# A change to a kernel

A Trainium2 kernel in raw Bass. Each change is traced through the code before it is run; then its result is given, and at the end why.

## The inputs

From the reference program:

~~~python
kernel_name = 'mk_decoder_postln_d1_seqx_r8_e9cbe8'
~~~

The reference program's inputs, by name, type and shape:

~~~text
x: float32 [8, 128, 128]
ctx_1024: float32 [8, 128, 128]
L0_attn_qkv_w: float32 [384, 128]
L0_attn_qkv_b: float32 [384]
L0_attn_proj_w: float32 [128, 128]
L0_attn_proj_b: float32 [128]
L0_attn_rel_emb: float32 [16, 199, 8]
L0_xattn_wq: float32 [128, 128]
L0_xattn_wk: float32 [128, 128]
L0_xattn_wv: float32 [128, 128]
L0_xattn_wo: float32 [128, 128]
L0_ffn_router_w: float32 [64, 128]
L0_ffn_correction_bias: float32 [64]
L0_ffn_up_w: float32 [64, 128, 64]
L0_ffn_down_w: float32 [64, 64, 128]
L0_ffn_shared_up_w: float32 [128, 256]
L0_ffn_shared_down_w: float32 [256, 128]
~~~

## The kernel

This version passes the check below. Parts that the changes do not touch are left out, as marked.

~~~python
from contextlib import ExitStack
import concourse.bass as bass
from concourse import mybir
F32 = mybir.dt.float32
BF16 = mybir.dt.bfloat16
F16 = mybir.dt.float16
F32R = mybir.dt.float32r
ALU = mybir.AluOpType
ACT = mybir.ActivationFunctionType
AX = mybir.AxisListType
NB, L, D = 8, 128, 128
H, HD = 16, 8
NG, GH = 4, 4
MAX_REL = 100
NREL = 2 * MAX_REL - 1
REL0 = L - MAX_REL
NEG = 1.0e8
CAUSAL = -1.0e30
SCALE = float(HD) ** -0.5
EPS = 1e-5
TINY = 1e-18
E, TOPK, EG, TOPG = 64, 8, 8, 4
ES = E // EG
IM = 64
NPAIR = E // 2
NSH = 2
ROUTE_SCALE = 2.5
HB = 4
HT = HB * L
NV = HD + 1
NU = NB * NG
STAGES = 2 * NU
LT = 2
LV = LT + 1
MOE0 = STAGES + 1
CH = NPAIR + NSH
ROOTS, ROOT_RING = 2, 5
ROOT_SETS = NPAIR // ROOTS
EARLY = ROOTS
LD = 4
STEPS = MOE0 + 2 * CH + LD
R = LD + 1
PARTS = 15
GATHERED, BACK, TURN, PROJ, LOG, NORM, TOKENS, USE = 6, 8, 9, 10, 11, 12, 13, 14
LAST_TOKENS = NG * (2 * NB - 1) + TOKENS + 2
BATCHES = [(range(0, 2), 1.9), (range(2, 4), 2.7), (range(4, 6), 1.4), (range(6, 8), 1.4)]
# ... lines 47 to 49 left out
PART_AT = (0, 0, 0, 1, 1, 1, 1, 2, 2, 3, 3, 3, 4, 4, 5)
def part_step(q, part):
    if q < 2:
        return ROUTE0[q] + PART_AT[part]
    return ROUTE0[q] + int(min(part, PARTS - 2) / BATCHES[q][1]) + (part == PARTS - 1)
ROOTS_AT = [part_step(q, PARTS - 1) for q in range(len(BATCHES))]
CT = [ROOTS_AT[1] + 1, ROOTS_AT[3] + 3]
def at_step(s, offset):
    B, rest = divmod(s - offset, NG)
    return B if rest == 0 and 0 <= B < 2 * NB else None
REPS = 4
ROWS = REPS * HD
RING = 3
REST2 = 2 * NB
BS, BX, BP, BO, BM, BN = (1, 4, 0), 2, (3, 7), 5, 6, 7
BH = (0, 1, 3, 4)
PREP_BANKS = [0, 1, 2, 3, 4, 6, 7]
WARM, HELD = 6, 2
TASKS = (["w_self", "x0", "x1", "q0", "q1", "rel", "k0", "k1", "v0", "v1", "w_cross", "ctx0", "ctx1",
          "vc0", "vc1", "w_router"]
         + [f"bias{n}" for n in range(L // 4)]
         + ["kc0", "kc1"])
def by_vector(task):
    if task.startswith("bias"):
        i = 4 * int(task[4:])
        return i < REL0 or i >= MAX_REL
    return task in ("w_self", "rel", "v0", "v1")
def out_count(task, vector):
    return sum(by_vector(t) == vector for t in TASKS[:TASKS.index(task) + 1])
def piece(n):
    size = 2 * E * IM // NB
    return n // (NB // 2), slice(n % (NB // 2) * size, (n % (NB // 2) + 1) * size)
def expert_weights(w_parts, way, c):
    per_piece = 2 * NPAIR // NB
    cols = slice(c % per_piece * 128, (c % per_piece + 1) * 128)
    return [w_parts[:, way * NB // 2 + c // per_piece, part, cols] for part in range(2)]
def h_bank(k):
    return (0, 1)[k % 2] if k < NSH + EARLY else BH[k % len(BH)]
def early_bank(c):
    return (3, 4)[c % 2]
def loads_of(n):
    return n // ROOT_RING + 1 - (n % ROOT_RING < EARLY // ROOTS)
def units_before(sets):
    f, m = sets // ROOT_SETS, sets % ROOT_SETS
    return f * CH + (NSH + m * ROOTS if m else 0)
def probs_by_vector(U):
    return U % 4 != 3 if U < NU else U % 4 == 0 and U < STAGES - 3 * NG
def shifted_by_vector(U):
    return NU <= U < NU + 4 * NG and U % 2 == 1
def head_of(g, h4):
    return 4 * h4 + g
def probs_copied(U):
    v = probs_by_vector(U)
    return v, sum(probs_by_vector(n) == v for n in range(U + 1))
def decoder_layer(nc, x, ctx_in, qkv_w, qkv_b, proj_w, proj_b, rel_emb, wq, wk, wv, wo,
                  router_w, corr, up_w, down_w, sh_up, sh_down, out):
    with ExitStack() as ctx:
        def sb(name, shape, dt=F32):
            return ctx.enter_context(nc.sbuf_tensor(name, shape, dt))
        def sem(name):
            return ctx.enter_context(nc.semaphore(name))
        ps = [ctx.enter_context(nc.psum_tensor(f"bank{n}", [128, 512], F32)) for n in range(8)]
        with ExitStack() as first:
            def sb1(name, shape, dt=F32):
                return first.enter_context(nc.sbuf_tensor(name, shape, dt))
# ... lines 115 to 126 left out
        with ExitStack() as second:
            def sb2(name, shape, dt=F32):
                return second.enter_context(nc.sbuf_tensor(name, shape, dt))
# ... lines 130 to 145 left out
        ident = sb("ident", [128, 128])
# ... lines 147 to 151 left out
        x_tok = sb("x_tok", [128, NB, D])
        ctx_tok = sb("ctx_tok", [128, NB, D])
        rw_raw = sb("rw_raw", [E, D])
        rel_raw = sb("rel_raw", [128, 2, D])
        rel_perm = sb("rel_perm", [128, 2, D])
        qkvb_raw = sb("qkvb_raw", [2, D])
        qkvb_perm = sb("qkvb_perm", [2, D])
        qkvb_col = sb("qkvb_col", [128, 2])
        kb_col = sb("kb_col", [128, 1])
# ... lines 161 to 164 left out
        w_t = sb("w_t", [128, 4, D])
        wc_t = sb("wc_t", [128, 4, D])
        rw_t = sb("rw_t", [128, E])
        rel_t = sb("rel_t", [128, 2 * L])
        x_t = sb("x_t", [128, NB * L])
# ... lines 170 to 177 left out
        q_dram, qc_dram = (nc.dram_tensor(f"{n}_dram", (2, D, NB * L), F32, kind="Internal").ap() for n in ("q", "qc"))
        k_dram, kc_dram = (nc.dram_tensor(f"{n}_dram", (REPS, D, NB * L), F32, kind="Internal").ap() for n in ("k", "kc"))
# ... lines 180 to 215 left out
        root_dram = nc.dram_tensor("root_dram", (E, NB * L), F32, kind="Internal").ap()
        y_t = sb("y_t", [128, HT])
        y_res = sb("y_res", [128, HB, D])
        y_stats = sb("y_stats", [128, HB, 6])
        y_mom = sb("y_mom", [128, HB, 2])
        y_ln = sb("y_ln", [128, HB])
        y_rstd = sb("y_rstd", [128, HB])
        y_out = ctx_tok
        loads = ["x0", "x1", "w", "w2", "rel", "rel2", "qkvb", "vb", "pb", "ctx", "c0", "c1", "c2", "c3", "rw", "corr",
                 "sup", "sdn", "piece0", "piece1"]
        ld = {n: sem(f"ld_{n}") for n in loads}
        ident_made = sem("ident_made")
        masks_made = sem("masks_made")
        consts_made = sem("consts_made")
        pads_made = sem("pads_made")
# ... lines 231 to 236 left out
        zeroed = sem("zeroed")
# ... lines 238 to 247 left out
        task_done = sem("task_done")
        scores_ready = sem("scores_ready")
# ... lines 250 to 268 left out
        out_v = sem("out_v")
        heads_made = sem("heads_made")
        rel_ordered = sem("rel_ordered")
# ... lines 272 to 303 left out
        out_a = sem("out_a")
# ... lines 305 to 319 left out
        def pos_rows(n):
            return pos[:, :, 4 * n:4 * n + 4].rearrange("p (b h) i -> p h b i", h=H)
        def bank_of(task):
            return ps[PREP_BANKS[TASKS.index(task) % len(PREP_BANKS)]]
        def first_root_tiles(q):
            seqs = BATCHES[q][0]
            if q < 2:
                at = slice(seqs[0] % HB, seqs[0] % HB + len(seqs))
                return root0[:, at, :], root_inv[:, at, :]
            at = 2 * len(seqs) * E * (q - 2)
            return tuple(ps[BX][:, at + n * len(seqs) * E:at + (n + 1) * len(seqs) * E]
                         .rearrange("p (n e) -> p n e", e=E) for n in range(2))
        def routing_tiles(q):
            seqs = BATCHES[q][0]
            size = len(seqs)
            at = slice(seqs[0] % HB, seqs[0] % HB + size)
            if q < 2:
                return (r_one[:, at, :], score[:, at, :], weight[:, at, :], erep[:, at, :], root_inv[:, at, :],
                        gtop[:, at, :], grep[:, at, :], gkeep[:, at, :], wsum[:, at])
            bank, small = ps[BN], 3 * size * E
            wide = [bank[:, n * size * E:(n + 1) * size * E].rearrange("p (n e) -> p n e", e=E) for n in range(3)]
            narrow = [bank[:, small + a * size:small + (a + n) * size].rearrange("p (n e) -> p n e", e=n)
                      for a, n in ((0, 8), (8, 16), (24, EG))]
            return (wide[0], wide[1], wide[2], wide[0], wide[0], *narrow, bank[:, small + 32 * size:small + 33 * size])
        @block.sync
        def _(sp):
            sp.dma_start(w_raw[:, 0:3, :], qkv_w.rearrange("(c r) d -> r c d", r=128)).then_inc(ld["w"], 16)
            sp.dma_start(w_raw[:, 3, :], proj_w).then_inc(ld["w2"], 16)
            for f in range(2):
                sp.dma_start(x_tok[:, f * HB:(f + 1) * HB, :],
                             x[f * HB:(f + 1) * HB].rearrange("b i d -> i b d")).then_inc(ld[f"x{f}"], 16)
            sp.dma_start(qkvb_raw[:, :], qkv_b[0:2 * D].rearrange("(c r) -> c r", r=128)).then_inc(ld["qkvb"], 16)
            rel_v = rel_emb.rearrange("h m d -> m h d")
            sp.dma_start(rel_raw[:, 0, :].rearrange("m (h d) -> m h d", h=H), rel_v[0:128]).then_inc(ld["rel"], 16)
            sp.dma_start(rel_raw[:, 1, :].rearrange("m (h d) -> m h d", h=H),
                         rel_v[NREL - 128:NREL]).then_inc(ld["rel2"], 16)
            sp.dma_start(ctx_tok[:, :, :], ctx_in.rearrange("b i d -> i b d")).then_inc(ld["ctx"], 16)
            sp.dma_start(vb_row[:, :], qkv_b[2 * D:3 * D].partition_broadcast(128)).then_inc(ld["vb"], 16)
            for n, w in enumerate((wq, wk, wv, wo)):
                sp.dma_start(wc_raw[:, n, :], w).then_inc(ld[f"c{n}"], 16)
            sp.dma_start(pb_row[:, :], proj_b.partition_broadcast(128)).then_inc(ld["pb"], 16)
            sp.dma_start(rw_raw[:, :], router_w).then_inc(ld["rw"], 16)
            sp.dma_start(corr_row[:, :], corr.partition_broadcast(128)).then_inc(ld["corr"], 16)
            sp.dma_start(shared[:, 0, :], sh_up).then_inc(ld["sup"], 16)
            sp.dma_start(shared[:, 1, :].rearrange("p (c d) -> p c d", c=NSH),
                         sh_down.rearrange("(c i) d -> i c d", c=NSH)).then_inc(ld["sdn"], 16)
            def keep(store, parts, what, cols, kept):
                for part in parts:
                    sp.dma_start(store[part, :, cols], what[:, cols]).then_inc(kept, 16)
            def gather(B):
                b, r = B % NB, B % RING
                cols = slice(b * L, (b + 1) * L)
                if B >= RING:
                    sp.wait_ge(scores_ready, NG * (B - RING + 1))
                queries, keys = (q_dram, k_dram) if B < NB else (qc_dram, kc_dram)
                for rep in range(2):
# ... lines 376 to 382 left out
            def load_piece(n):
                if n >= 2:
                    sp.wait_ge(w_split, n - 1)
                way, cols = piece(n)
                if way == 0:
                    sp.dma_start(incoming[:, n % 2, :].rearrange("p (e i) -> p e i", i=IM),
                                 up_w[cols.start // IM:cols.stop // IM].rearrange("e d i -> d e i"))\
                        .then_inc(ld[f"piece{n % 2}"], 16)
                else:
                    sp.dma_start(incoming[:, n % 2, :].rearrange("p (c d) -> p c d", d=D),
                                 down_w.rearrange("(c e) i d -> (e i) c d", e=2)[:, cols.start // D:cols.stop // D])\
                        .then_inc(ld[f"piece{n % 2}"], 16)
# ... lines 395 to 404 left out
            sp.wait_ge(k_kept, 16 * REPS)
            sp.wait_ge(zeroed, 2)
            gather(0)
            gather(1)
            sp.wait_ge(zeroed, 3)
            gather(2)
            load_piece(0)
# ... lines 412 to 449 left out
            def store(first, size):
                sp.dma_start(out[first:first + size].rearrange("b i d -> i b d"),
                             y_out[:, first:first + size, :]).then_inc(stored, 16)
# ... lines 453 to 459 left out
        def _(pool):
            chain = [0]
            def link(ins):
                chain[0] += 1
                ins.then_inc(pool_chain, 1)
                pool.wait_ge(pool_chain, chain[0])
# ... lines 466 to 510 left out
            for B in range(NB + 1):
                if B < NB:
                    pool.wait_ge(ld[f"piece{B % 2}"], 16 * (B // 2 + 1))
                    if B < 2:
                        pool.wait_ge(scores_ready, NG * (B + 1))
                    else:
                        pool.wait_ge(x_norm, B)
# ... lines 518 to 531 left out
            def tokens_low(b):
                cols = slice(b * L, (b + 1) * L)
                pool.wait_ge(xt_out, NB + b + 1)
                if b < HB:
                    link(nc.gpsimd.tensor_copy(x2_hi[:, cols], x2_t[:, cols]))
                nc.gpsimd.tensor_tensor(x2_lo[:, cols], x2_t[:, cols], x2_hi[:, cols],
                                        ALU.subtract).then_inc(x2_split, 1)
            def route_share(q):
# ... lines 540 to 542 left out
                pool.wait_ge(logit_exp, seqs[-1] + 1)
                pool.wait_ge(ld["corr"], 16)
                nc.gpsimd.tensor_scalar(r_one[:, at, :], r_exp[:, at, :], 1.0, None, ALU.add).then_inc(one_made, 1)
                pool.wait_ge(sig_made, q + 1)
# ... lines 547 to 551 left out
                nc.gpsimd.tensor_tensor(masked[:, at, :].rearrange("p n (g e) -> p (n g) e", g=EG),
                                        biased[:, at, :].rearrange("p n (g e) -> p (n g) e", g=EG),
                                        gkeep[:, at, :].rearrange("p n g -> p (n g)").unsqueeze(2)
                                        .broadcast_to([128, size * EG, ES]), ALU.mult).then_inc(masked_made, 1)
                pool.wait_ge(chosen_made, q + 1)
                nc.gpsimd.tensor_tensor(weight[:, at, :], score[:, at, :], chosen[:, at, :], ALU.mult)\
# ... lines 558 to 585 left out
        def _(pe):
            def start(task):
                n = TASKS.index(task)
                if n >= len(PREP_BANKS):
                    before = TASKS[n - len(PREP_BANKS)]
                    v = by_vector(before)
                    pe.wait_ge(out_v if v else out_a, out_count(before, v))
            def transposes(task, blocks, rows=128):
                start(task)
                for n, src in enumerate(blocks):
                    cols = src.shape[0]
                    last = nc.tensor.transpose(bank_of(task)[:, n * 128:n * 128 + cols], src, ident[0:cols, 0:cols])
                last.then_inc(task_done, 1)
            def project(task, w, src, half):
                start(task)
                nc.tensor.matmul(bank_of(task)[:, :], w, src[:, half * HT:(half + 1) * HT],
                                 start=True, stop=True).then_inc(task_done, 1)
            def values(task, w, src, half):
                start(task)
                for n in range(HB):
                    b = half * HB + n
                    last = nc.tensor.matmul(bank_of(task)[:, n * D:(n + 1) * D], src[:, b * L:(b + 1) * L], w,
                                            start=True, stop=True)
                last.then_inc(task_done, 1)
            pe.wait_ge(idle_made, 1)
            def keep_busy(times):
                for n in range(times):
                    nc.tensor.matmul(ps[PREP_BANKS[-1]][:, 0:128], y_t[:, 0:128], y_t[:, 128:256],
                                     start=True, stop=True)
            keep_busy(WARM)
            pe.wait_ge(ident_made, 1)
            pe.wait_ge(ld["w"], 16)
            pe.wait_ge(ld["w2"], 16)
            transposes("w_self", [w_raw[:, n, :] for n in range(4)])
            keep_busy(1)
            pe.wait_ge(ld["x0"], 16)
            transposes("x0", [x_tok[:, b, :] for b in range(HB)])
            keep_busy(1)
            pe.wait_ge(ld["x1"], 16)
            transposes("x1", [x_tok[:, b, :] for b in range(HB, NB)])
            pe.wait_ge(out_v, out_count("w_self", True))
            pe.wait_ge(out_a, out_count("x0", False))
            project("q0", w_t[:, 0, :], x_t, 0)
            pe.wait_ge(bias_ordered, 1)
            nc.tensor.transpose(ps[5][:, 0:2], qkvb_perm[:, :], ident[0:2, 0:2]).then_inc(bias_col, 1)
            pe.wait_ge(out_a, out_count("x1", False))
            project("q1", w_t[:, 0, :], x_t, 1)
            pe.wait_ge(rel_ordered, 1)
            transposes("rel", [rel_perm[:, 0, :], rel_perm[:, 1, :]])
            project("k0", w_t[:, 1, :], x_t, 0)
            project("k1", w_t[:, 1, :], x_t, 1)
            values("v0", w_t[:, 2, :], x_t, 0)
            values("v1", w_t[:, 2, :], x_t, 1)
            for n in range(4):
                pe.wait_ge(ld[f"c{n}"], 16)
            transposes("w_cross", [wc_raw[:, n, :] for n in range(4)])
            pe.wait_ge(ld["ctx"], 16)
            transposes("ctx0", [ctx_tok[:, b, :] for b in range(HB)])
            transposes("ctx1", [ctx_tok[:, b, :] for b in range(HB, NB)])
            pe.wait_ge(out_a, out_count("ctx1", False))
            values("vc0", wc_t[:, 2, :], ctx_t, 0)
            values("vc1", wc_t[:, 2, :], ctx_t, 1)
            pe.wait_ge(ld["rw"], 16)
            transposes("w_router", [rw_raw[:, :]])
            pe.wait_ge(out_v, out_count("rel", True))
            for n in range(L // 4):
                start(f"bias{n}")
# ... lines 653 to 661 left out
            project("kc1", wc_t[:, 1, :], ctx_t, 1)
            pe.wait_ge(out_v, sum(by_vector(t) for t in TASKS))
            pe.wait_ge(out_a, sum(not by_vector(t) for t in TASKS) - 2)
            pe.wait_ge(bank_zero, 1)
            pe.wait_ge(consts_made, 1)
            pe.wait_ge(pads_made, 4)
            def product(bank, w, act, first, last, low=None):
                for n, (a, b) in enumerate(((0, 0), (1, 0), (0, 1))):
                    if n == 2 and low is not None:
                        pe.wait_ge(lo_ready, low)
                    ins = nc.tensor.matmul(bank, w[a], act[b], start=(first and n == 0), stop=(last and n == 2),
                                           skip_group_check=True)
                return ins
            def scores(U):
                B, g = U // NG, U % NG
                b, r, bank = B % NB, B % RING, ps[BS[U % 3]]
                if U == 2:
                    pe.wait_ge(out_a, sum(not by_vector(t) for t in TASKS))
                if U >= 3:
                    pe.wait_ge(exp_done, U - 2)
                if g == 0:
                    pe.wait_ge(stack_here[r], 16 * (2 + GH) * (B // RING + 1))
                if U < NU:
                    for h4 in range(GH):
# ... lines 686 to 693 left out
                nc.tensor.matmul(bank[:, :], q_stk[r][:, g, :], k_bd[r][:, g].rearrange("p h j -> p (h j)"),
                                 start=False, stop=True, skip_group_check=True).then_inc(scores_ready, 1)
            def wait_probs(U):
                v, n = probs_copied(U)
                pe.wait_ge(pt_out_v if v else pt_out_a, n)
            def transpose_probs(U):
                pe.wait_ge(exp_done, U + 1)
                if U >= 2:
                    wait_probs(U - 2)
                for h4 in range(GH):
                    last = nc.tensor.transpose(ps[BP[U % 2]][:, h4 * L:(h4 + 1) * L],
                                               probs[:, U % 3, h4 * L:(h4 + 1) * L], ident[:, :])
                last.then_inc(probst_ready, 1)
            def values_of(U):
                B, g = U // NG, U % NG
                wait_probs(U)
                if g == 0 and B >= 1:
                    pe.wait_ge(ot_out, B)
                for h4 in range(GH):
                    last = nc.tensor.matmul(ps[BO][32 * h4:32 * h4 + NV, g * L:(g + 1) * L],
                                            v_aug[:, B // NB, B % NB, head_of(g, h4), :],
                                            probs_t[:, U % 3, h4 * L:(h4 + 1) * L], start=True, stop=True)
                last.then_inc(pv_done, 1)
            def read_tokens(B):
                pe.wait_ge(qc_out, B + 1) if B < NB else pe.wait_ge(logit_exp, B - NB + 1)
            def back(B):
                pe.wait_ge(ot_out, B + 1)
                if B >= 1:
                    pe.wait_ge(on_ready, B)
                if B >= 2:
                    read_tokens(B - 2)
                for g in range(NG):
                    last = nc.tensor.transpose(ps[BM][:, g * 128:(g + 1) * 128], o_t[:, B % 2, g * 128:(g + 1) * 128],
                                               ident[:, :])
                last.then_inc(back_ready, 1)
            def turn_outputs(B):
                pe.wait_ge(on_ready, B + 1)
                if B >= 1:
                    pe.wait_ge(mom_ready, B)
                nc.tensor.transpose(ps[BX][:, 0:128], o_norm[:, B % 2, :], ident[:, :]).then_inc(ont_ready, 1)
            def output_projection(B):
                pe.wait_ge(ont_out, B + 1)
                w = w_t[:, 3, :] if B < NB else wc_t[:, 3, :]
                nc.tensor.matmul(ps[BX][:, 0:D], on_t[:, B % 2, :], w, start=True, stop=True)\
                    .then_inc(proj_ready, 1)
            def turn_tokens(B):
                pe.wait_ge(x_norm, B + 1)
                src = (x1_tok if B < NB else x2_tok)[:, B % NB, :]
                pe.wait_ge(on_ready, min(B + 2, 2 * NB))
                nc.tensor.transpose(ps[BM][:, 0:D], src, ident[:, :]).then_inc(xt_ready, 1)
            def use_tokens(B):
                b = B % NB
                pe.wait_ge(xt_out, B + 1)
                if B < NB:
                    nc.tensor.matmul(ps[BM][:, 0:L], wc_t[:, 0, :], x1_t[:, b % 2, :], start=True, stop=True)\
                        .then_inc(q_ready, 1)
                else:
                    nc.tensor.matmul(ps[BM][:, 0:E], x2_t[:, b * L:(b + 1) * L], rw_t[:, :],
                                     start=True, stop=True).then_inc(logit_ready, 1)
            def hold_clock():
                pe.wait_ge(exp_done, STAGES - 2)
                for n in range(HELD):
                    nc.tensor.matmul(ps[4][:, :].rearrange("p (h j) -> p h j", h=GH), identb[:, :],
                                     causal[:, :].unsqueeze(1).broadcast_to([128, GH, L]), start=True, stop=True)
            def turn_weights(f):
                pe.wait_ge((root_made, root_ready)[f], 2)
                for n in range(HB):
                    last = nc.tensor.transpose(ps[(4, BN)[f]][0:E, n * L:(n + 1) * L], root[:, n, :], ident[:, :])
                last.then_inc(ct_ready, 1)
# ... lines 763 to 782 left out
            def spread_root(c):
                if c == 0:
                    wait_probs(STAGES - 1)
                    pe.wait_ge(ct_out, 1)
                    pe.wait_ge(consts_made, 5)
                if c >= 2:
                    pe.wait_ge(root_copied, c - 1)
                nc.tensor.matmul(ps[early_bank(c)][:, :],
                                 pick[:, c, :], root_t[:, 0:HT], start=True, stop=True).then_inc(root_spread, 1)
            def expert_down(k):
                f, c = k // CH, k % CH - NSH
# ... lines 794 to 804 left out
            def turn_y(f):
                pe.wait_ge(y_out_t, f + 1)
                pe.wait_ge(on_ready, 2 * NB)
                read_tokens(2 * NB - 1)
                for n in range(HB):
                    last = nc.tensor.transpose(ps[BM][:, n * D:(n + 1) * D], y_t[:, n * L:(n + 1) * L], ident[:, :])
                last.then_inc(yback_ready, 1)
# ... lines 812 to 876 left out
        def _(act):
            chain = [0]
            def link(ins):
                chain[0] += 1
                ins.then_inc(a_chain, 1)
                act.wait_ge(a_chain, chain[0])
            act.preload_act_table_set("natural_log_exp_and_others")
            def done(task):
                act.wait_ge(task_done, TASKS.index(task) + 1)
                return bank_of(task)[:, :]
            act.wait_ge(ident_made, 1)
            for keys in (k_bd0, k_bd1):
                nc.scalar.mul(keys[:, :, :, :].rearrange("p g h j -> p (g h) j"),
                              ident[:, :].unsqueeze(1).broadcast_to([128, NG * GH, L]), 0.0).then_inc(zeroed, 1)
            nc.scalar.copy(x_t[:, 0:HT], done("x0")).then_inc(out_a, 1)
            nc.scalar.copy(x_t[:, HT:], done("x1")).then_inc(out_a, 1)
            act.wait_ge(bias_col, 1)
            link(nc.scalar.copy(qkvb_col[:, :], ps[5][:, 0:2]))
            nc.scalar.activation(q_t[:, 0:HT], done("q0"), ACT.Identity, bias=qkvb_col[:, 0:1]).then_inc(out_a, 1)
            nc.scalar.activation(q_t[:, HT:], done("q1"), ACT.Identity, bias=qkvb_col[:, 0:1]).then_inc(out_a, 1)
            link(nc.scalar.mul(kb_col[:, :], qkvb_col[:, 1:2], SCALE))
            for f in range(2):
                nc.scalar.activation(k_t[:, f * HT:(f + 1) * HT], done(f"k{f}"), ACT.Identity, bias=kb_col[:, :],
                                     scale=SCALE).then_inc(out_a, 1)
            for c in range(2):
                nc.scalar.copy(wc_t[:, c, :].rearrange("p (d h) -> p h d", h=H),
                               done("w_cross")[:, c * D:(c + 1) * D].rearrange("p (h d) -> p h d", h=H))
            nc.scalar.copy(wc_t[:, 2:4, :].rearrange("p c d -> p (c d)"), done("w_cross")[:, 2 * D:4 * D])\
                .then_inc(out_a, 1)
            nc.scalar.copy(ctx_t[:, 0:HT], done("ctx0")).then_inc(out_a, 1)
            nc.scalar.copy(ctx_t[:, HT:], done("ctx1")).then_inc(out_a, 1)
            for f in range(2):
                nc.scalar.copy(v_aug[:, 1, f * HB:(f + 1) * HB, :, 0:HD].rearrange("p b h d -> p (b h) d"),
                               done(f"vc{f}").rearrange("p (n d) -> p n d", d=HD)).then_inc(out_a, 1)
            nc.scalar.copy(rw_t[:, :], done("w_router")[:, 0:E]).then_inc(out_a, 1)
            act.wait_ge(out_a, out_count("k1", False))
            nc.scalar.copy(q_hi[:, :].bitcast(F32R), q_t[:, :]).then_inc(q_high, 1)
            nc.scalar.copy(k_hi[:, :].bitcast(F32R), k_t[:, :]).then_inc(k_high, 1)
            for n in range(L // 4):
                if not by_vector(f"bias{n}"):
                    nc.scalar.copy(pos_rows(n), done(f"bias{n}").rearrange("p (i h b) -> p h b i", i=4, h=H))\
                        .then_inc(out_a, 1)
            act.wait_ge(k_kept, 16 * REPS)
            nc.scalar.mul(kc_t[:, 0:HT], done("kc0"), SCALE).then_inc(out_a, 1)
            nc.scalar.mul(kc_t[:, HT:], done("kc1"), SCALE).then_inc(out_a, 1)
            act.wait_ge(consts_made, 4)
            def exps(U):
                act.wait_ge(max_ready, U + 1)
                if shifted_by_vector(U):
                    nc.scalar.activation(probs[:, U % 3, :], probs[:, U % 3, :], ACT.Exp).then_inc(exp_done, 1)
                    return
                if U >= 3:
                    act.wait_ge(probst_ready, U - 2)
                for h4 in range(GH):
                    last = nc.scalar.activation(probs[:, U % 3, h4 * L:(h4 + 1) * L],
                                                ps[BS[U % 3]][:, h4 * L:(h4 + 1) * L], ACT.Exp,
                                                bias=neg_max[:, U % 4, h4:h4 + 1])
                last.then_inc(exp_done, 1)
            def probs_out(U):
                act.wait_ge(probst_ready, U + 1)
                if U >= 3:
                    act.wait_ge(pv_done, U - 2)
                nc.scalar.copy(probs_t[:, U % 3, :], ps[BP[U % 2]][:, :]).then_inc(pt_out_a, 1)
            def outputs_out(B):
                act.wait_ge(pv_done, NG * (B + 1))
                if B >= 2:
                    act.wait_ge(back_ready, B - 1)
                nc.scalar.copy(o_t[:, B % 2, :], ps[BO][:, :]).then_inc(ot_out, 1)
            def turned_out(B):
                act.wait_ge(ont_ready, B + 1)
                if B >= 2:
                    act.wait_ge(proj_ready, B - 1)
                nc.scalar.copy(on_t[:, B % 2, :], ps[BX][:, 0:128]).then_inc(ont_out, 1)
            def log_variance(B):
                act.wait_ge(mom_ready, B + 1)
                chain[0] += 1
                nc.scalar.activation(ln_var[:, B % 2], moments[:, B % 2, 1:2], ACT.Ln, bias=eps_col[:, :])\
                    .then_inc(a_chain, 1)
            def deviation(B):
                act.wait_ge(a_chain, chain[0])
                nc.scalar.activation(rstd[:, B % 2], ln_var[:, B % 2], ACT.Exp, scale=-0.5).then_inc(rstd_ready, 1)
            def tokens_out(B):
                act.wait_ge(xt_ready, B + 1)
                b = B % NB
                if 2 <= B < NB:
                    act.wait_ge(q_ready, B - 1)
                if B == NB:
                    act.wait_ge(task_done, len(TASKS))
                dst = x1_t[:, b % 2, :] if B < NB else x2_t[:, b * L:(b + 1) * L]
                if B >= NB + HB:
                    nc.scalar.copy(x2_hi[:, b * L:(b + 1) * L], ps[BM][:, 0:D])
                nc.scalar.copy(dst, ps[BM][:, 0:D]).then_inc(xt_out, 1)
            def queries_out(B):
                b = B % NB
                if B < NB:
                    act.wait_ge(q_ready, b + 1)
                    if b == 0:
                        act.wait_ge(q_split, 1)
                    nc.scalar.copy(q_t[:, b * L:(b + 1) * L], ps[BM][:, 0:L]).then_inc(qc_out, 1)
                else:
                    act.wait_ge(logit_ready, b + 1)
# ... lines 978 to 981 left out
            def weights_out(f):
                act.wait_ge(ct_ready, f + 1)
                if f == 0:
                    for n in range(2):
                        act.wait_ge(qc_kept[n], 16 * 2 * (NB // 2))
                nc.scalar.mul(root_t[:, f * HT:(f + 1) * HT], ps[(4, BN)[f]][0:E, :], (0.5, 1.0)[f]).then_inc(ct_out, 1)
            def first_roots(q):
                seqs = BATCHES[q][0]
                at = slice(seqs[0] % HB, seqs[0] % HB + len(seqs))
                act.wait_ge(comb_made if q < 2 else comb_ready, q % 2 + 1)
                link(nc.scalar.activation(comb_ln[:, at, :], comb[:, at, :], ACT.Ln, bias=tiny_col[:, :]))
                base, inverse = first_root_tiles(q)
                nc.scalar.activation(base, comb_ln[:, at, :], ACT.Exp, scale=0.5)
                nc.scalar.activation(inverse, comb_ln[:, at, :], ACT.Exp, scale=-0.5).then_inc(root_newton, 1)
            def root_out(c):
                if c == 0:
                    act.wait_ge(w_split, NB)
                act.wait_ge(root_spread, c + 1)
                nc.scalar.copy(roots[:, c // ROOTS, c % ROOTS], ps[early_bank(c)][:, :]).then_inc(root_copied, 1)
            def squares(k):
                act.wait_ge(scaled_ready, k + 1)
                if k >= 3:
                    act.wait_ge(lo_ready, k - 2)
                if k >= R:
                    act.wait_ge(down_done, k - R + 1)
                nc.scalar.activation(unit[:, k % 3], scaled[:, k % 3], ACT.Square)
                nc.scalar.activation(unit_hi[:, k % R], scaled[:, k % 3], ACT.Square).then_inc(hi_ready, 1)
            def y_copy(f):
                act.wait_ge(down_done, (f + 1) * CH)
                nc.scalar.copy(y_t[:, :], ps[(BO, BN)[f]][:, :]).then_inc(y_out_t, 1)
            def y_deviation(f):
                act.wait_ge(ymom_ready, f + 1)
                link(nc.scalar.activation(y_ln[:, :], y_mom[:, :, 1], ACT.Ln, bias=eps_col[:, :]))
                nc.scalar.activation(y_rstd[:, :], y_ln[:, :], ACT.Exp, scale=-0.5).then_inc(yrstd_ready, 1)
            for s in range(STEPS):
                k = s - MOE0
# ... lines 1018 to 1056 left out
            for p in range(2):
# ... lines 1058 to 1061 left out
                link(nc.scalar.activation(y_ln[:, at], y_mom[:, at, 1], ACT.Ln, bias=eps_col[:, :]))
                nc.scalar.activation(y_rstd[:, at], y_ln[:, at], ACT.Exp, scale=-0.5).then_inc(half_rstd, 1)
        @block.vector
        def _(dve):
            chain = [0]
            def link(ins):
                chain[0] += 1
                ins.then_inc(v_chain, 1)
                dve.wait_ge(v_chain, chain[0])
            def mark(ins):
                chain[0] += 1
                ins.then_inc(v_chain, 1)
            def settle():
                if chain[0]:
                    dve.wait_ge(v_chain, chain[0])
            def done(task):
                dve.wait_ge(task_done, TASKS.index(task) + 1)
                return bank_of(task)[:, :]
            nc.vector.memset(y_t[:, 0:256], 1.0).then_inc(idle_made, 1)
            nc.vector.memset(ps[BO][:, :], 0.0).then_inc(bank_zero, 1)
            dve.wait_ge(ident_made, 1)
            nc.vector.tensor_reduce(head_mask[:, :], ident[:, :].rearrange("p (d h) -> p h d", h=H), AX.X, ALU.add).then_inc(heads_made, 1)
            for c in range(2):
                nc.vector.tensor_copy(w_t[:, c, :].rearrange("p (d h) -> p h d", h=H),
                                      done("w_self")[:, c * D:(c + 1) * D]
                                      .rearrange("p (h d) -> p h d", h=H))
            nc.vector.tensor_copy(w_t[:, 2:4, :].rearrange("p c d -> p (c d)"), done("w_self")[:, 2 * D:4 * D])\
                .then_inc(out_v, 1)
            dve.wait_ge(ld["qkvb"], 16)
            nc.vector.tensor_copy(qkvb_perm[:, :].rearrange("p (d h) -> p h d", h=H),
                                  qkvb_raw[:, :].rearrange("p (h d) -> p h d", h=H))\
                .then_inc(bias_ordered, 1)
            dve.wait_ge(ld["rel"], 16)
            nc.vector.tensor_copy(rel_perm[:, 0, :].rearrange("p (d h) -> p h d", h=H),
                                  rel_raw[:, 0, :].rearrange("p (h d) -> p h d", h=H))
            dve.wait_ge(ld["rel2"], 16)
            nc.vector.tensor_copy(rel_perm[:, 1, :].rearrange("p (d h) -> p h d", h=H),
                                  rel_raw[:, 1, :].rearrange("p (h d) -> p h d", h=H))\
                .then_inc(rel_ordered, 1)
            dve.wait_ge(pads_made, 3)
            dve.wait_ge(heads_made, 1)
            def spread_queries(c):
                if c >= 2:
                    dve.wait_ge(task_done, TASKS.index(f"bias{8 * (c - 1) - 1}") + 1)
                src = q_t[:, 32 * NB * c:32 * NB * (c + 1)].rearrange("p (i b) -> p i b", b=NB)
                for h in range(H):
                    last = nc.vector.tensor_scalar(q_spread[:, c % 2, :, h * NB:(h + 1) * NB], src,
                                                   head_mask[:, h:h + 1], None, ALU.mult)
                last.then_inc(spread_ready, 1)
            def values_out(half):
                nc.vector.tensor_tensor(v_aug[:, 0, half * HB:(half + 1) * HB, :, 0:HD],
                                        done(f"v{half}").rearrange("p (b h d) -> p b h d", b=HB, h=H),
                                        vb_row[:, :].rearrange("p (h d) -> p h d", h=H).unsqueeze(1)
                                        .broadcast_to([128, HB, H, HD]), ALU.add).then_inc(out_v, 1)
            def bias_out(n):
                nc.vector.tensor_tensor(pos_rows(n), done(f"bias{n}").rearrange("p (i h b) -> p h b i", i=4, h=H),
                                        rel_mask[:, 4 * n:4 * n + 4].unsqueeze(1).unsqueeze(1)
                                        .broadcast_to([128, H, NB, 4]), ALU.add).then_inc(out_v, 1)
            dve.wait_ge(out_a, out_count("q0", False))
            spread_queries(0)
            turned = done("rel")
            nc.vector.tensor_copy(rel_t[:, REL0:REL0 + 128], turned[:, 0:128])
            nc.vector.tensor_copy(rel_t[:, REL0 + 128:REL0 + NREL], turned[:, 256 - (NREL - 128):256]).then_inc(out_v, 1)
            dve.wait_ge(ld["vb"], 16)
            values_out(0)
            values_out(1)
            spread_queries(1)
            dve.wait_ge(masks_made, 1)
            for n in range(L // 4):
                if n == 7:
                    dve.wait_ge(out_a, out_count("q1", False))
                if n in (7, 16):
                    spread_queries(2 + (n > 8))
# ... lines 1135 to 1150 left out
            def probs_out(U):
                dve.wait_ge(probst_ready, U + 1)
                if U >= 3:
                    dve.wait_ge(pv_done, U - 2)
                nc.vector.tensor_copy(probs_t[:, U % 3, :], ps[BP[U % 2]][:, :]).then_inc(pt_out_v, 1)
            def normalise(B):
                dve.wait_ge(back_ready, B + 1)
                if B >= 2:
                    dve.wait_ge(ont_ready, B - 1)
                o = ps[BM][:, :].rearrange("p (h c) -> p h c", h=H)
                link(nc.vector.reciprocal(rden[:, B % 2, :], o[:, :, HD]))
                nc.vector.tensor_tensor(o_norm[:, B % 2, :].rearrange("p (h g d) -> p g h d", h=GH, g=NG),
                                        o[:, :, 0:HD].rearrange("p (g h) d -> p g h d", g=NG),
                                        rden[:, B % 2, :].rearrange("p (g h) -> p g h", g=NG).unsqueeze(3)
                                        .broadcast_to([128, NG, GH, HD]), ALU.mult).then_inc(on_ready, 1)
            def residual(B):
                dve.wait_ge(proj_ready, B + 1)
                if B == 0:
                    dve.wait_ge(xb_made, 1)
                base = (x_tok if B < NB else x1_tok)[:, B % NB, :]
                link(nc.vector.tensor_tensor(res[:, B % 2, :], ps[BX][:, 0:D], base, ALU.add))
                link(nc.vector.bn_stats(stats[:, B % 2, :], res[:, B % 2, :]))
                nc.vector.bn_aggr(moments[:, B % 2, :], stats[:, B % 2, :]).then_inc(mom_ready, 1)
            def layer_norm(B):
                dve.wait_ge(rstd_ready, B + 1)
                dst = (x1_tok if B < NB else x2_tok)[:, B % NB, :]
                nc.vector.scalar_tensor_tensor(dst, res[:, B % 2, :], moments[:, B % 2, 0:1],
                                               rstd[:, B % 2, :].broadcast_to([128, D]),
                                               ALU.subtract, ALU.mult).then_inc(x_norm, 1)
# ... lines 1180 to 1294 left out
            def y_residual(f, part):
                if part == 1:
                    for n in range(HB):
                        last = nc.vector.bn_stats(y_stats[:, n, :], y_res[:, n, :])
                    link(last)
                    for n in range(HB):
                        last = nc.vector.bn_aggr(y_mom[:, n, :], y_stats[:, n, :])
                    last.then_inc(ymom_ready, 1)
                    return
                dve.wait_ge(yback_ready, f + 1)
                link(nc.vector.tensor_tensor(y_res[:, :, :].rearrange("p n d -> p (n d)"), ps[BM][:, :],
                                             x2_tok[:, f * HB:(f + 1) * HB, :].rearrange("p n d -> p (n d)"), ALU.add))
            def y_norm(f):
                dve.wait_ge(yrstd_ready, f + 1)
                for n in range(HB):
                    last = nc.vector.tensor_scalar(y_out[:, f * HB + n, :], y_res[:, n, :], y_mom[:, n, 0:1],
                                                   y_rstd[:, n:n + 1], ALU.subtract, ALU.mult)
                last.then_inc(y_done, 1)
# ... lines 1313 to 1359 left out
_INS = ["x", "ctx_1024", "L0_attn_qkv_w", "L0_attn_qkv_b", "L0_attn_proj_w", "L0_attn_proj_b", "L0_attn_rel_emb",
        "L0_xattn_wq", "L0_xattn_wk", "L0_xattn_wv", "L0_xattn_wo", "L0_ffn_router_w", "L0_ffn_correction_bias",
        "L0_ffn_up_w", "L0_ffn_down_w", "L0_ffn_shared_up_w", "L0_ffn_shared_down_w"]
def kernel(**inputs):
# ... lines 1364 to 1369 left out
    for name in _INS:
        a = _np.ascontiguousarray(inputs[name])
        arrays[f"in_{name}"] = a
        args.append(nc.dram_tensor(f"in_{name}", a.shape, _mybir.dt.from_np(a.dtype), kind="ExternalInput").ap())
    args.append(nc.dram_tensor("out_0", (NB, L, D), F32, kind="ExternalOutput").ap())
# ... lines 1375 to 1378 left out
~~~

## The check

Each version is built for the chip and then run in the instruction-level simulator with its race detector on. The run must end, and the outputs must be finite and agree with the reference within bounds. A version can fail by a data race, a semaphore race, a deadlock, NaN or inf, wrong values, a read of memory that it has not written, or a refusal by the build. The simulator fills memory that was never written with NaN and refuses most reads of bytes that still belong to an earlier tile. The race detector takes semaphore waits and drains, with what follows from them, as order. Queue order serves between TensorE's matmuls and transposes, except in the row-tile case below; on another engine it does not order a compute instruction's write after an earlier compute instruction's read, whatever the distance. It also counts as data races, when nothing orders them, two engines on one PSUM bank and 32-partition quadrant, reads included; two matmuls from different row tiles of one tiling mode into one bank and quadrant; and two Pool instructions in which different Q7 cores both read or both write the same 16 partitions, the cores being counted from each operand's start partition. A wait on an engine's compute instruction covers its earlier compute instructions. Most reads of SBUF or PSUM bytes last written under another tensor's name are refused, padding included.

## Change 1, to the kernel above

~~~diff
--- before.py
+++ after.py
@@ -64,8 +64,8 @@
 BS, BX, BP, BO, BM, BN = (1, 4, 0), 2, (3, 7), 5, 6, 7
 BH = (0, 1, 3, 4)
 PREP_BANKS = [0, 1, 2, 3, 4, 6, 7]
-WARM, HELD = 6, 2
-TASKS = (["w_self", "x0", "x1", "q0", "q1", "rel", "k0", "k1", "v0", "v1", "w_cross", "ctx0", "ctx1",
+WARM, HELD = 4, 2
+TASKS = (["w_q", "x0", "w_kv", "q0", "x1", "k0", "q1", "k1", "v0", "v1", "rel", "w_cross", "ctx0", "ctx1",
           "vc0", "vc1", "w_router"]
          + [f"bias{n}" for n in range(L // 4)]
          + ["kc0", "kc1"])
@@ -73,7 +73,7 @@
     if task.startswith("bias"):
         i = 4 * int(task[4:])
         return i < REL0 or i >= MAX_REL
-    return task in ("w_self", "rel", "v0", "v1")
+    return task in ("w_q", "w_kv", "rel", "v0", "v1")
 def out_count(task, vector):
     return sum(by_vector(t) == vector for t in TASKS[:TASKS.index(task) + 1])
 def piece(n):
@@ -221,7 +221,7 @@
         y_ln = sb("y_ln", [128, HB])
         y_rstd = sb("y_rstd", [128, HB])
         y_out = ctx_tok
-        loads = ["x0", "x1", "w", "w2", "rel", "rel2", "qkvb", "vb", "pb", "ctx", "c0", "c1", "c2", "c3", "rw", "corr",
+        loads = ["x0", "x1", "w", "wkv", "w2", "rel", "rel2", "qkvb", "vb", "pb", "ctx", "c0", "c1", "c2", "c3", "rw", "corr",
                  "sup", "sdn", "piece0", "piece1"]
         ld = {n: sem(f"ld_{n}") for n in loads}
         ident_made = sem("ident_made")
@@ -343,12 +343,16 @@
             return (wide[0], wide[1], wide[2], wide[0], wide[0], *narrow, bank[:, small + 32 * size:small + 33 * size])
         @block.sync
         def _(sp):
-            sp.dma_start(w_raw[:, 0:3, :], qkv_w.rearrange("(c r) d -> r c d", r=128)).then_inc(ld["w"], 16)
-            sp.dma_start(w_raw[:, 3, :], proj_w).then_inc(ld["w2"], 16)
+            sp.dma_start(w_raw[:, 0, :], qkv_w[0:128]).then_inc(ld["w"], 16)
             for f in range(2):
                 sp.dma_start(x_tok[:, f * HB:(f + 1) * HB, :],
                              x[f * HB:(f + 1) * HB].rearrange("b i d -> i b d")).then_inc(ld[f"x{f}"], 16)
-            sp.dma_start(qkvb_raw[:, :], qkv_b[0:2 * D].rearrange("(c r) -> c r", r=128)).then_inc(ld["qkvb"], 16)
+                if f == 0:
+                    sp.dma_start(qkvb_raw[:, :], qkv_b[0:2 * D].rearrange("(c r) -> c r", r=128))\
+                        .then_inc(ld["qkvb"], 16)
+                    sp.dma_start(w_raw[:, 1:3, :], qkv_w[128:384].rearrange("(c r) d -> r c d", r=128))\
+                        .then_inc(ld["wkv"], 16)
+            sp.dma_start(w_raw[:, 3, :], proj_w).then_inc(ld["w2"], 16)
             rel_v = rel_emb.rearrange("h m d -> m h d")
             sp.dma_start(rel_raw[:, 0, :].rearrange("m (h d) -> m h d", h=H), rel_v[0:128]).then_inc(ld["rel"], 16)
             sp.dma_start(rel_raw[:, 1, :].rearrange("m (h d) -> m h d", h=H),
@@ -615,27 +619,29 @@
             keep_busy(WARM)
             pe.wait_ge(ident_made, 1)
             pe.wait_ge(ld["w"], 16)
-            pe.wait_ge(ld["w2"], 16)
-            transposes("w_self", [w_raw[:, n, :] for n in range(4)])
+            transposes("w_q", [w_raw[:, 0, :]])
             keep_busy(1)
             pe.wait_ge(ld["x0"], 16)
             transposes("x0", [x_tok[:, b, :] for b in range(HB)])
-            keep_busy(1)
-            pe.wait_ge(ld["x1"], 16)
-            transposes("x1", [x_tok[:, b, :] for b in range(HB, NB)])
-            pe.wait_ge(out_v, out_count("w_self", True))
+            pe.wait_ge(ld["wkv"], 16)
+            transposes("w_kv", [w_raw[:, 1, :], w_raw[:, 2, :]])
+            pe.wait_ge(out_v, out_count("w_q", True))
             pe.wait_ge(out_a, out_count("x0", False))
             project("q0", w_t[:, 0, :], x_t, 0)
             pe.wait_ge(bias_ordered, 1)
             nc.tensor.transpose(ps[5][:, 0:2], qkvb_perm[:, :], ident[0:2, 0:2]).then_inc(bias_col, 1)
+            pe.wait_ge(ld["x1"], 16)
+            transposes("x1", [x_tok[:, b, :] for b in range(HB, NB)])
+            pe.wait_ge(out_v, out_count("w_kv", True))
+            project("k0", w_t[:, 1, :], x_t, 0)
             pe.wait_ge(out_a, out_count("x1", False))
             project("q1", w_t[:, 0, :], x_t, 1)
-            pe.wait_ge(rel_ordered, 1)
-            transposes("rel", [rel_perm[:, 0, :], rel_perm[:, 1, :]])
-            project("k0", w_t[:, 1, :], x_t, 0)
             project("k1", w_t[:, 1, :], x_t, 1)
             values("v0", w_t[:, 2, :], x_t, 0)
             values("v1", w_t[:, 2, :], x_t, 1)
+            pe.wait_ge(ld["w2"], 16)
+            pe.wait_ge(rel_ordered, 1)
+            transposes("rel", [rel_perm[:, 0, :], rel_perm[:, 1, :], w_raw[:, 3, :]])
             for n in range(4):
                 pe.wait_ge(ld[f"c{n}"], 16)
             transposes("w_cross", [wc_raw[:, n, :] for n in range(4)])
@@ -884,20 +890,15 @@
             def done(task):
                 act.wait_ge(task_done, TASKS.index(task) + 1)
                 return bank_of(task)[:, :]
-            act.wait_ge(ident_made, 1)
-            for keys in (k_bd0, k_bd1):
-                nc.scalar.mul(keys[:, :, :, :].rearrange("p g h j -> p (g h) j"),
-                              ident[:, :].unsqueeze(1).broadcast_to([128, NG * GH, L]), 0.0).then_inc(zeroed, 1)
             nc.scalar.copy(x_t[:, 0:HT], done("x0")).then_inc(out_a, 1)
-            nc.scalar.copy(x_t[:, HT:], done("x1")).then_inc(out_a, 1)
             act.wait_ge(bias_col, 1)
             link(nc.scalar.copy(qkvb_col[:, :], ps[5][:, 0:2]))
             nc.scalar.activation(q_t[:, 0:HT], done("q0"), ACT.Identity, bias=qkvb_col[:, 0:1]).then_inc(out_a, 1)
+            nc.scalar.copy(x_t[:, HT:], done("x1")).then_inc(out_a, 1)
+            link(nc.scalar.mul(kb_col[:, :], qkvb_col[:, 1:2], SCALE))
+            nc.scalar.activation(k_t[:, 0:HT], done("k0"), ACT.Identity, bias=kb_col[:, :], scale=SCALE).then_inc(out_a, 1)
             nc.scalar.activation(q_t[:, HT:], done("q1"), ACT.Identity, bias=qkvb_col[:, 0:1]).then_inc(out_a, 1)
-            link(nc.scalar.mul(kb_col[:, :], qkvb_col[:, 1:2], SCALE))
-            for f in range(2):
-                nc.scalar.activation(k_t[:, f * HT:(f + 1) * HT], done(f"k{f}"), ACT.Identity, bias=kb_col[:, :],
-                                     scale=SCALE).then_inc(out_a, 1)
+            nc.scalar.activation(k_t[:, HT:], done("k1"), ACT.Identity, bias=kb_col[:, :], scale=SCALE).then_inc(out_a, 1)
             for c in range(2):
                 nc.scalar.copy(wc_t[:, c, :].rearrange("p (d h) -> p h d", h=H),
                                done("w_cross")[:, c * D:(c + 1) * D].rearrange("p (h d) -> p h d", h=H))
@@ -912,6 +913,10 @@
             act.wait_ge(out_a, out_count("k1", False))
             nc.scalar.copy(q_hi[:, :].bitcast(F32R), q_t[:, :]).then_inc(q_high, 1)
             nc.scalar.copy(k_hi[:, :].bitcast(F32R), k_t[:, :]).then_inc(k_high, 1)
+            act.wait_ge(ident_made, 1)
+            for keys in (k_bd0, k_bd1):
+                nc.scalar.mul(keys[:, :, :, :].rearrange("p g h j -> p (g h) j"),
+                              ident[:, :].unsqueeze(1).broadcast_to([128, NG * GH, L]), 0.0).then_inc(zeroed, 1)
             for n in range(L // 4):
                 if not by_vector(f"bias{n}"):
                     nc.scalar.copy(pos_rows(n), done(f"bias{n}").rearrange("p (i h b) -> p h b i", i=4, h=H))\
@@ -1081,23 +1086,15 @@
             nc.vector.memset(ps[BO][:, :], 0.0).then_inc(bank_zero, 1)
             dve.wait_ge(ident_made, 1)
             nc.vector.tensor_reduce(head_mask[:, :], ident[:, :].rearrange("p (d h) -> p h d", h=H), AX.X, ALU.add).then_inc(heads_made, 1)
-            for c in range(2):
-                nc.vector.tensor_copy(w_t[:, c, :].rearrange("p (d h) -> p h d", h=H),
-                                      done("w_self")[:, c * D:(c + 1) * D]
-                                      .rearrange("p (h d) -> p h d", h=H))
-            nc.vector.tensor_copy(w_t[:, 2:4, :].rearrange("p c d -> p (c d)"), done("w_self")[:, 2 * D:4 * D])\
-                .then_inc(out_v, 1)
+            nc.vector.tensor_copy(w_t[:, 0, :].rearrange("p (d h) -> p h d", h=H),
+                                  done("w_q")[:, 0:D].rearrange("p (h d) -> p h d", h=H)).then_inc(out_v, 1)
             dve.wait_ge(ld["qkvb"], 16)
             nc.vector.tensor_copy(qkvb_perm[:, :].rearrange("p (d h) -> p h d", h=H),
                                   qkvb_raw[:, :].rearrange("p (h d) -> p h d", h=H))\
                 .then_inc(bias_ordered, 1)
-            dve.wait_ge(ld["rel"], 16)
-            nc.vector.tensor_copy(rel_perm[:, 0, :].rearrange("p (d h) -> p h d", h=H),
-                                  rel_raw[:, 0, :].rearrange("p (h d) -> p h d", h=H))
-            dve.wait_ge(ld["rel2"], 16)
-            nc.vector.tensor_copy(rel_perm[:, 1, :].rearrange("p (d h) -> p h d", h=H),
-                                  rel_raw[:, 1, :].rearrange("p (h d) -> p h d", h=H))\
-                .then_inc(rel_ordered, 1)
+            nc.vector.tensor_copy(w_t[:, 1, :].rearrange("p (d h) -> p h d", h=H),
+                                  done("w_kv")[:, 0:D].rearrange("p (h d) -> p h d", h=H))
+            nc.vector.tensor_copy(w_t[:, 2, :], done("w_kv")[:, D:2 * D]).then_inc(out_v, 1)
             dve.wait_ge(pads_made, 3)
             dve.wait_ge(heads_made, 1)
             def spread_queries(c):
@@ -1119,12 +1116,20 @@
                                         .broadcast_to([128, H, NB, 4]), ALU.add).then_inc(out_v, 1)
             dve.wait_ge(out_a, out_count("q0", False))
             spread_queries(0)
-            turned = done("rel")
-            nc.vector.tensor_copy(rel_t[:, REL0:REL0 + 128], turned[:, 0:128])
-            nc.vector.tensor_copy(rel_t[:, REL0 + 128:REL0 + NREL], turned[:, 256 - (NREL - 128):256]).then_inc(out_v, 1)
+            dve.wait_ge(ld["rel"], 16)
+            nc.vector.tensor_copy(rel_perm[:, 0, :].rearrange("p (d h) -> p h d", h=H),
+                                  rel_raw[:, 0, :].rearrange("p (h d) -> p h d", h=H))
+            dve.wait_ge(ld["rel2"], 16)
+            nc.vector.tensor_copy(rel_perm[:, 1, :].rearrange("p (d h) -> p h d", h=H),
+                                  rel_raw[:, 1, :].rearrange("p (h d) -> p h d", h=H))\
+                .then_inc(rel_ordered, 1)
             dve.wait_ge(ld["vb"], 16)
             values_out(0)
             values_out(1)
+            turned = done("rel")
+            nc.vector.tensor_copy(rel_t[:, REL0:REL0 + 128], turned[:, 0:128])
+            nc.vector.tensor_copy(rel_t[:, REL0 + 128:REL0 + NREL], turned[:, 256 - (NREL - 128):256])
+            nc.vector.tensor_copy(w_t[:, 3, :], turned[:, 256:384]).then_inc(out_v, 1)
             spread_queries(1)
             dve.wait_ge(masks_made, 1)
             for n in range(L // 4):
~~~

### Trace

1. The hunks in order.
   - WARM goes from 6 to 4. TASKS is reordered: `w_self` is split into `w_q` and `w_kv`, `x1` follows `q0`, and `rel` follows `v1`. `by_vector` is changed to match.
   - `loads` gains `wkv`. The sync queue loads `w_raw[:, 0]`, then x0, qkvb, `w_raw[:, 1:3]`, x1, `w_raw[:, 3]`.
   - TensorE issues the new order, and `rel` gains a third block, `w_raw[:, 3, :]`.
   - ScalarE reorders its copies and moves the zeroing of `k_bd0` and `k_bd1` (semaphore `zeroed`) behind `k_hi`.
   - VectorE splits the `w_t` copies, moves the `rel_perm` copies behind `spread_queries(0)`, reads `rel` after the values, and writes `w_t[:, 3, :]` there.

2. Does the issue order on TensorE match TASKS? The indices are w_q 0, x0 1, w_kv 2, q0 3, x1 4, k0 5, q1 6, k1 7, v0 8, v1 9, rel 10, w_cross 11, ctx0 12, ctx1 13, vc0 14, vc1 15, w_router 16, bias0 17 to bias31 48, kc0 49, kc1 50. The printed calls run in that order up to w_router, and the bias loop and `kc1` follow. `task_done` therefore reaches index + 1 exactly when that task completes.

3. Do the output counts match?
   - ScalarE increments `out_a` for x0, q0, x1, k0, q1, k1, w_cross, ctx0, ctx1, vc0, vc1, w_router: 1 to 12, the non-vector order of TASKS.
   - VectorE increments `out_v` for w_q, w_kv, v0, v1, rel: 1 to 5, also in order.
   - `out_count("x1", False)` is 3, `("q1", False)` is 5, `("ctx1", False)` is 9 and `("rel", True)` is 5. Each names its own copy.

4. Bank reuse, seven banks [0,1,2,3,4,6,7].
   - k1 (7) takes bank 0 after w_q, out_v 1. v0 takes bank 1 after x0, out_a 1. v1 takes bank 2 after w_kv, out_v 2.
   - rel takes bank 3 after q0, out_a 2. w_cross takes bank 4 after x1, out_a 3. ctx0 takes bank 6 after k0, out_a 4. ctx1 takes bank 7 after q1, out_a 5.
   - vc0 takes bank 0 after k1, out_a 6. vc1 and w_router wait for out_v 3 and 4. bias0 takes bank 3 and waits for out_v 5, the last rel copy.
   - In the middle, bias7 (24) takes bank 3 after bias0, a vector task. At the end, kc1 (50) takes bank 1 after bias26 (43), also a vector task, and `start` computes that count from the list.
   - `keep_busy` writes bank 7, first needed by q1 (6). Both calls precede q1 on TensorE, so no reader is there.

5. Are projection operands ready?
   - q0 reads `w_t[:, 0, :]` after out_v 1 and the first half of `x_t` after out_a 1.
   - k0 waits for out_v 2, which covers `w_t[:, 1]` by the earlier copy on the same engine and `w_t[:, 2]` by its own increment.
   - q1 waits for out_a 3, so the second half of `x_t` is there. k1, v0 and v1 come later and inherit these waits.

6. Bank 5: the memset on VectorE precedes `bias_ordered`, which TensorE awaits before `transpose(ps[5][:, 0:2], ...)`. ScalarE reads after `bias_col`. `kb_col` is linked before the k0 activation, and `qkvb_col` is linked before its readers, so the ScalarE read-after-write accesses have waits.

7. Can the new order block itself?
   - TensorE waits for `bias_ordered` after q0. VectorE reaches it after w_q and the qkvb load, without needing w_kv output.
   - VectorE then needs `done("w_kv")`, issued before q0. `spread_queries(0)` waits for out_a 2: ScalarE needs x0, bias_col and q0, all issued.
   - `rel_ordered` comes before `values_out(0)`, so rel on TensorE is fed while v0 and v1 precede it. VectorE then waits for v0, v1 and rel in the order TensorE issues them.
   - `pads_made` 3 comes from unprinted lines; nothing printed makes it depend on moved work. No cycle is seen.

8. The third rel block: `n * 128` with n = 2 gives columns 256 to 383 of bank 3, within 512. The relative tables use columns 0 to 127 and 185 to 255 (NREL is 199, so 71 columns). `w_t[:, 3, :]` copies 256 to 383, the plain order used before. Its source waits for `ld["w2"]`. Its reader, `output_projection`, follows the full out_v wait, and VectorE's final rel increment covers the earlier rel copies.

9. The DMA slices: row blocks 0, 1:3 and 3 of `w_raw` cover all four. `qkv_w[128:384]` with r=128 gives c = 2. Each has its own semaphore with one increment of 16, and TensorE waits for each before its first read. As the Trainium skill's DMA page says, completion is only known at the full 16, and each wait is for 16.

10. VectorE query spreading: c = 0 and 1 read `q_t` columns 0 to 511, all of q0. c = 2 starts at n == 7 after out_a 5, which is q1. `head_mask` still has `heads_made`. Each half of `rel_perm` has one write before its only printed reader.

11. The moved zeroing: could `zeroed` be met wrongly?
   - Sync waits for 2 and then 3, so a third increment exists in unprinted lines. If its producer were ordered only behind `q_high`, say, the move would undo that order.
   - If it waits for the tail of preparation, it is safe: bias7 to bias24 are ScalarE copies after the zeroing, and bias31 (48) reuses the bank of bias24 (41), so its start waits for an out_a past the zeroing.
   - The producer is in lines left out, so this stays a risk and not a finding.
   - For the two printed buffers, `gather(0)` and `gather(1)` still follow `zeroed` 2. ScalarE awaits `ident_made` before reading `ident`, and its `k_kept` wait comes after the zeroing, so it cannot hold it back.

12. Other unprinted consumers: gather and the pool's use of `x_tok` may wait on out_a or task_done. Counts built with `out_count` or `TASKS.index` follow the new list. Reuse of `w_raw` bytes, if any, is unprinted; its last read is now at rel, still before w_cross.

13. Weighing: counts, banks, load semaphores and operand readiness agree on every printed path. The riskiest new access is the late read of `w_raw[:, 3, :]` with its copy from bank 3, closed by `pe.wait_ge(ld["w2"], 16)`, `done("rel")` and the out_v 5 wait of bias0. The residual risk is a semaphore race on `zeroed` through unseen lines. The forecast is a pass.

Verdict before the run: it passes the check (chance of passing: 80 in 100).

### Result

The version failed with a data race.

~~~text
PsumBankConflict: PSUM bank conflict (core 0): Activation READ(bank1) and the earlier PE WRITE(bank1) both use PSUM bank 1, partitions 0-31, and nothing orders them: the earlier instruction is PE instruction #188 and engine Activation is only synchronized with PE instructions through #183.
Prior Instruction I-1002 :  PE Matmult out=[dt.float32@bank1_set:[[512, 128], [1, 512]]] in=[dt.float32r@k_bd0_set:[[2048, 128], [1, 512]], dt.float32r@q_stk0_set:[[512, 128], [1, 128]]] start_tensor_calc=False stop_tensor_calc=True tile_size=(128, 128) tile_position=(0, 0)  update:S[scores_ready]++1
Current Instruction I-3024 : ACT Activation wait:S[task_done]>=51 out=[dt.float32@k_t_set+512:[[1024, 128], [1, 512]]] in=[dt.float32@bank1_set:[[512, 128], [1, 512]], 0, 0.3535533905932738, 0] func=ActivationFunctionType.Identity  update:S[out_a]++1
~~~

## Trying a fix

The message pairs the ScalarE read of bank 1 for `kc1` (it waits for `task_done` 51, scale 0.3535) with TensorE's #188, a matmul of `scores(0)` into `ps[BS[0]]`, bank 1. Splitting `w_self` in TASKS adds one task, so `kc0` and `kc1` move from indices 48 and 49 to 49 and 50. Modulo seven that turns banks 7 and 0 into 0 and 1. Before U == 0 TensorE waits for all `out_a` but two; the two left out are exactly these copies, and on TensorE `scores(2)` is the first to await them. `scores(0)` can therefore overwrite `kc1` unread. A repair must keep both copies off banks 1 and 4. Rotating PREP_BANKS by one place restores 7 and 0, where a wait at U == 0 would make the first scores await both copies.

~~~diff
--- before.py
+++ after.py
@@ -64,5 +64,5 @@
 BS, BX, BP, BO, BM, BN = (1, 4, 0), 2, (3, 7), 5, 6, 7
 BH = (0, 1, 3, 4)
-PREP_BANKS = [0, 1, 2, 3, 4, 6, 7]
+PREP_BANKS = [7, 0, 1, 2, 3, 4, 6]
 WARM, HELD = 4, 2
 TASKS = (["w_q", "x0", "w_kv", "q0", "x1", "k0", "q1", "k1", "v0", "v1", "rel", "w_cross", "ctx0", "ctx1",
~~~

`kc0` returns to bank 7 and `kc1` to bank 0, first reused by `transpose_probs(1)` and `scores(2)`, as in the passing kernel. Reuse inside the preparation goes by index modulo seven and is unchanged. `keep_busy` moves to bank 6, whose first task is still `q1`. Risks are a left-out line that names a preparation bank, and a fault in the moved `zeroed` or `w_raw` accesses that shows only later. A pass is more likely than not. Chance of passing: 82 in 100.

The patched version passed the check.

The run confirms that the rotation removes the reported conflict and that nothing else then fails the check; the patched version was not run on a chip. It cures the fault and adds no wait. It gives up no part of the change, but shifts every preparation task's bank and sends `keep_busy` to bank 6. Keeping both copies off banks 1 and 4 is one repair, and not, as "must" above has it, the only one. The other place is `if U == 2:` in `scores`: awaiting the full `out_a` at U == 0 would also remove the conflict, but it would order the first two scores behind both copies.

## Why change 1 failed

The rule is in the check's text and in the Trainium skill's PSUM page: guard PSUM by bank and quadrant, whatever the address. In the kernel before the change, the waits sufficed because of where the two late tasks lay. Bank 0 is first reused by `scores(2)`, behind the full `out_a` wait. Bank 7 is first reused by `transpose_probs(1)`, whose `exp_done` wait covers earlier ScalarE copies.

On a chip an overlap raises `PSUM_COLLISION`, and a write landing first destroys the keys. How often the timing allows it is not run.

The trace in hindsight. Step 4 is the place. It computed "kc1 (50) takes bank 1 after bias26 (43)" and looked only at the bank's previous owner. It never asked who writes the bank next, and never set bank 1 beside `BS, BX, BP, BO, BM, BN = (1, 4, 0), 2, (3, 7), 5, 6, 7`.

The printed `- 2` in the `out_a` wait, together with `if U == 2:` in `scores`, shows that two copies may still be pending when the first two score banks are written. Doing the modulo for the last two tasks under both lists would have shown the move.

Step 13's claim that banks agree "on every printed path" is therefore false, and its "riskiest new access" is the wrong one. Step 11's worry about `zeroed` was not what the run reported, and the patched version passed with the zeroing still moved.

To carry over. When a change adds, removes or moves an entry in a list that rotates buffers by index, recompute the last owners' banks and check them against the next stage's first writes, especially where a wait deliberately leaves the last few copies out.
